# A change to a kernel

A Trainium2 kernel in raw Bass. Each change is traced through the code before it is run; then its result is given, and at the end why.

## The inputs

From the reference program:

~~~python
kernel_name = 'mk_seq_preln_d1_jaxref_r4_0ed402'
~~~

The reference program's inputs, by name, type and shape:

~~~text
L0_attn_x: float32 [4, 1024, 256]
L0_attn_Wq: float32 [256, 256]
L0_attn_bq: float32 [256]
L0_attn_Wk: float32 [256, 256]
L0_attn_bk: float32 [256]
L0_attn_Wv: float32 [256, 256]
L0_attn_bv: float32 [256]
L0_attn_Wo: float32 [256, 256]
L0_attn_bo: float32 [256]
L0_ffn_norm_weight: float32 [256]
L0_ffn_gate_weight: bfloat16 [8, 256]
L0_ffn_gate_bias: bfloat16 [8]
L0_ffn_mlp1_weight: bfloat16 [8, 512, 256]
L0_ffn_mlp1_bias: bfloat16 [8, 512]
L0_ffn_mlp2_weight: bfloat16 [8, 256, 256]
L0_ffn_mlp2_bias: bfloat16 [8, 256]
~~~

## The kernel

This version passes the check below. Parts that the changes do not touch are left out, as marked.

~~~python
from contextlib import ExitStack
import concourse.bass as bass
from concourse import mybir
FP32 = mybir.dt.float32
FP32R = mybir.dt.float32r
BF16 = mybir.dt.bfloat16
INT32 = mybir.dt.int32
ALU = mybir.AluOpType
ACT = mybir.ActivationFunctionType
AX_X = mybir.AxisListType.X
P = 128
B, L, E = 4, 1024, 256
H, HD = 16, 16
NE, TOPK, FI = 8, 2, 256
LIMIT, ALPHA, EPS = 7.0, 1.702, 1e-5
CT = E // P
TT = L // P
HG = 4
NG = H // HG
KT = L // P
STEPS = NG * KT
C = 512
NCH = L // C
TC = C // P
NF = 2 * NE
SROWS = 6 * HD
MROWS = 2
VW = HD + 1
SCALE = HD ** -0.5
SAFE_SCORE = 60.0
PRODUCTS = ((0, 3), (1, 2), (2, 1))
def looped(value):
    return not isinstance(value, int)
def block_kernel(nc, x, wqk, bqk, wv, bv, wo, bo, nw, gate, gate_b, w1, b1, w2, b2, rope, ident_in, heads_in, rank_in, ones_in,
                 out, safe_score=SAFE_SCORE):
    AT = {"x_in": 0, "stats1": 2, "rstd1": 3, "xn": 5, "xT0": 7, "xT1": 8, "qk0": 10, "qk1": 16, "qk2": 22, "qk3": 30,
# ... lines 37 to 41 left out
    PREP = {}
    POST = {}
    EXPERTS = {}
    def place(table, half, *stages):
        table.setdefault(divmod(half, 2), []).extend(stages)
    for st in ("x_in", "stats1", "rstd1", "xn"):
# ... lines 48 to 54 left out
        for st in ("rope", "part1", "length", "part2", "part3"):
# ... lines 56 to 58 left out
    for st in ("x1_in", "x1_b", "stats2", "rstd2", "xc", "ss", "ms", "rrms", "nf", "nfT", "logits", "gates1", "etop",
               "gates2", "combT"):
# ... lines 61 to 71 left out
        h, after = (FFN0 + (i * 3 // 2 * 2 if PAIRED else 3 * i) for i in (f, f + 1))
        for st, off in (("tanh", TANH), ("hidden", HIDDEN), ("w2", W2AT), ("lo", LO)):
            place(EXPERTS, (after + off - 2) if off >= 2 else h + off, (st, f))
    h = FFN0 + ((NF + LAG - 1) * 3 // 2 * 2 if PAIRED else 3 * (NF + LAG - 1)) + 1
    FINAL = h // 2
    place(EXPERTS, h, ("final", 0))
    ORDER = ("down", "tanh", "hidden", "w2", "lo", "up", "final")
    for l in EXPERTS.values():
        l.sort(key=lambda e: (ORDER.index(e[0]), e[1]))
    HEAD = [("stats1", 0, 0), ("rstd1", 0, 0), ("xn", 0, 0), ("x_in", 0, 1), ("early", 0, 0), ("xT", 0, 0), ("xT", 1, 0)]
# ... lines 82 to 104 left out
    HEAD_BANKS = 4
    FILLS = ("xT", "qk", "v", "length", "wo", "nfT", "logits", "combT", "b2")
    PREP_FILLS = sum(st in FILLS for l in PREP.values() for st, _ in l)
    POST_FILLS = sum(st in FILLS for l in POST.values() for st, _ in l)
    class Beside:
        def at(self, base, b, n, prep, post):
            self.n, self.last = base, None
            if looped(base) or base:
                for step in range(STEPS):
                    for half in range(2):
                        for _ in self.stages(b, n, step, half, prep, post, False):
                            pass
                self.n = base
# ... lines 118 to 134 left out
        def head(self):
            made = []
            for st, a, n in HEAD:
                k = (self.n, made[-HEAD_BANKS] if len(made) >= HEAD_BANKS else None, True)
                if st in FILLS:
                    made.append((st, a, n))
                    self.n, self.last = self.n + 1, made[-1]
                yield st, a, 0, n, k
    ctx = ExitStack()
    with ctx:
        def sb(name, shape, dt):
            return ctx.enter_context(nc.sbuf_tensor(name, shape, dt))
        def ps(name, shape, dt):
            return ctx.enter_context(nc.psum_tensor(name, shape, dt))
        def sem(name):
            return ctx.enter_context(nc.semaphore(name))
        def scratch(name, shape, dt):
            return nc.dram_tensor(name, shape, dt, kind="Internal").ap()
# ... lines 153 to 163 left out
        nw_sb = sb("nw_sb", [P, E], FP32)
        gate_sb = sb("gate_sb", [P, CT, NE], BF16)
        gate_b_sb = sb("gate_b_sb", [P, NE], BF16)
        b1_sb = sb("b1_sb", [P, NE, 2, CT], BF16)
        b1f = sb("b1f", [P, NE, 2, CT], FP32)
        b2_sb = sb("b2_sb", [NE, E], BF16)
        b2f = sb("b2f", [NE, E], FP32)
        cos_sb = sb("cos_sb", [P, L], FP32)
        sin_sb = sb("sin_sb", [P, L], FP32)
# ... lines 173 to 175 left out
        same_head = sb("same_head", [P, P], BF16)
        rank = sb("rank", [P, NE], FP32)
        half_pow = sb("half_pow", [P, TC], FP32)
        X = sb("X", [P, TC, E], FP32)
# ... lines 180 to 187 left out
        V = sb("V", [P, KT, H, VW], FP32)
# ... lines 189 to 191 left out
        O = sb("O", [P, 2, C], FP32)
# ... lines 193 to 195 left out
        rec_c = sb("rec_c", [P, 16], FP32)
        Mt = sb("Mt", [H, MROWS, L], BF16)
        mx = sb("mx", [P, TT, H], FP32)
        X1s = sb("X1s", [P, 2, TC, E], FP32)
        xc = sb("xc", [P, 2, TC, E], BF16)
        nf = sb("nf", [P, TC, E], BF16)
        x2b = sb("x2b", [P, TC, E], BF16)
        nfT = sb("nfT", [P, CT, C], BF16)
        acc = sb("acc", [P, TC, E], FP32)
        combT = sb("combT", [NE, C], FP32)
        W1 = sb("W1", [P, 2, CT, 2 * FI], BF16)
        W2b = sb("W2b", [P, 2, CT * E], BF16)
        W2 = sb("W2", [P, 2, CT * E], FP32R)
        act_hi = sb("act_hi", [P, 2, CT, C], FP32R)
        act_lo = sb("act_lo", [P, 2, CT, C], FP32R)
        g_sb = sb("g_sb", [P, 2, C], FP32)
        l_sb = sb("l_sb", [P, 2, C], FP32)
        th_sb = sb("th_sb", [P, 2, C], FP32)
        act_sb = sb("act_sb", [P, 2, C], FP32)
        st1, st2 = sb("st1", [P, TC, 6], FP32), sb("st2", [P, TC, 6], FP32)
        mv1, mv2 = sb("mv1", [P, TC, 2], FP32), sb("mv2", [P, TC, 2], FP32)
        var1, rstd1, var2, rstd2, ss, ms, rrms, top1, top2, pickm, dtop, etop, w_1, w_2 = (
            sb(n, [P, TC], FP32) for n in ("var1", "rstd1", "var2", "rstd2", "ss", "ms", "rrms", "top1", "top2",
                                           "pickm", "dtop", "etop", "w_1", "w_2"))
        sqs = sb("sqs", [P, E], FP32)
        nsq = sb("nsq", [P, 2, 4], FP32)
        nsq2 = sb("nsq2", [P, 2], FP32)
        nsqa = sb("nsqa", [P, 2], FP32)
        bound = sb("bound", [P, 1], FP32)
        exact_flag = sb("exact_flag", [P, B], INT32)
        lgb = sb("lgb", [P, TC, NE], BF16)
        lgt, pick, oh1, oh2, lg2, comb, combh = (
            sb(n, [P, TC, NE], FP32) for n in ("lgt", "pick", "oh1", "oh2", "lg2", "comb", "combh"))
        S = ps("S", [P, 2, 2 * C], FP32)
        OP = ps("OP", [P, C], FP32)
        A = ps("A", [P, C], FP32)
        BB = ps("BB", [P, C], FP32)
        D = ps("D", [P, C], FP32)
        c_ld, c_late, c_set, c_set2, passed = (sem(n) for n in ("c_ld", "c_late", "c_set", "c_set2", "passed"))
        d_full = sem("d_full")
        x_ld, stat1, aggr1, var1_s, rstd1_s, xn_s, xnT_s = (
            sem(n) for n in ("x_ld", "stat1", "aggr1", "var1_s", "rstd1_s", "xn_s", "xnT_s"))
        qk_b, qk_sw, qk_cos, qk_sin, qk_rot, qk_p1, qk_sq, qk_r1, qk_p2, qk_p3 = (
            sem(n) for n in ("qk_b", "qk_sw", "qk_cos", "qk_sin", "qk_rot", "qk_p1", "qk_sq", "qk_r1", "qk_p2", "qk_p3"))
        scr_w = [sem("scr_w0"), sem("scr_w1")]
        nrm_red, nsq_s, nsqa_s, bound_s, flag_s = (sem(n) for n in ("nrm_red", "nsq_s", "nsqa_s", "bound_s", "flag_s"))
        vn_s, v_s = sem("vn_s"), sem("v_s")
        ex_ld = [sem("ex_ld0"), sem("ex_ld1")]
        ex_mm, ex_red, ex_t, m_set, m_w, m_zero = (sem(n) for n in ("ex_mm", "ex_red", "ex_t", "m_set", "m_w", "m_zero"))
        st_ld = [sem("st_ld0"), sem("st_ld1")]
        s_done, exp_done, av_done = sem("s_done"), sem("exp_done"), sem("av_done")
        o_ev, o_w, o_r, sum_r, rec_s, rec_w, rec_r, on_s = (
            sem(n) for n in ("o_ev", "o_w", "o_r", "sum_r", "rec_s", "rec_w", "rec_r", "on_s"))
        x1_ld, x1_b, x1_s, stat2, aggr2, var2_s, rstd2_s, xc_s, ss_s, ms_s, rrms_s, nf_s, nfT_s = (
            sem(n) for n in ("x1_ld", "x1_b", "x1_s", "stat2", "aggr2", "var2_s", "rstd2_s", "xc_s", "ss_s", "ms_s",
                             "rrms_s", "nf_s", "nfT_s"))
        gating, dtop_s, etop_s, comb_s, combT_s, acc_s = (
            sem(n) for n in ("gating", "dtop_s", "etop_s", "comb_s", "combT_s", "acc_s"))
        w1_ld, w2_ld = [sem("w1_ld0"), sem("w1_ld1")], [sem("w2_ld0"), sem("w2_ld1")]
        w2_s, m1_mm, g_s, l_s, th_s, t1_s, act_s, hi_s, lo_s, m2_mm, m2_ev = (
            sem(n) for n in ("w2_s", "m1_mm", "g_s", "l_s", "th_s", "t1_s", "act_s", "hi_s", "lo_s", "m2_mm", "m2_ev"))
        cb_s, fo_s, x2_s, out_w = sem("cb_s"), sem("fo_s"), sem("x2_s"), sem("out_w")
        N_LOADS, N_LATE = 6, 11
        N_CONST_SET2 = 5
        STACK = 16 * (2 * len(PRODUCTS) + 1)
        EX_STACK = 16 * 2 * len(PRODUCTS)
        GATES1, GATING = 13, 18
        PAIRS = 2 * STEPS
        x_v = x.rearrange("b (n t p) c -> (b n) p t c", p=P, t=TC)
        out_v = out.rearrange("b (n t p) c -> (b n) p t c", p=P, t=TC)
        def bank_of(filling):
            k, _, ahead = filling
            return (D, A, BB, OP)[k % HEAD_BANKS] if ahead else D
        def in_head(u):
            return not looped(u) and u < NCH
        def alone(u):
            return not looped(u) and u == B * NCH - 1
        def expert_banks(u, i):
            if alone(u):
                s_banks = [S[:, k // 2, C * (k % 2):C * (k % 2 + 1)] for k in range(4)]
                return (A[:, :], s_banks[0])[i % 2], (BB[:, :], s_banks[1])[i % 2], s_banks[2 + i % 2]
            return A[:, :], BB[:, :], D[:, :]
        def wait_apart(engine, *waits):
            for signal, value in waits:
                engine.wait_ge(signal, value)
                engine.sem_inc(passed, 1)
        FILLED0 = NCH * PREP_FILLS
        FILLED1 = FILLED0 + NCH * PREP_FILLS + POST_FILLS
        LOOP_FILLS = NCH * (PREP_FILLS + POST_FILLS)
        FILLED3 = FILLED1 + 2 * LOOP_FILLS
        FILLED4 = FILLED3 + NCH * POST_FILLS
        def run(engine, beside, stage, attend, start, turn):
# ... lines 288 to 292 left out
            def body(b, prep, base):
                beside.at(base, b - 1, NCH - 1, True, looped(b) or b >= 1)
                for n in range(NCH):
                    w = NCH * b + n
                    for s in range(STEPS):
                        def aside(place):
                            for now in beside.stages(b, n, s, place, prep, looped(b) or w >= 1, looped(b) or w >= 2):
                                stage(*now)
                        attend(b, n, s, prep, aside)
                if prep:
                    turn(b + 1)
# ... lines 304 to 308 left out
            for step in range(FINAL + 1):
                for place in range(2):
                    attend(B, 0, step, False, None, place)
                    left = (B, 0, step, place, False, True, True) if step < STEPS else (B, 1, step - STEPS, place, False, False, True)
                    for now in beside.stages(*left):
                        stage(*now)
        block = ctx.enter_context(nc.Block())
        @block.sync
        def _(sp):
# ... lines 318 to 321 left out
            late = (
# ... lines 323 to 325 left out
                (gate_sb[:, :, :], gate.rearrange("(c p) n -> p c n", p=P)),
                (gate_b_sb[:, :], gate_b[None, :].to_broadcast([P, NE])),
                (b1_sb[:, :, :, :], b1), (b2_sb[:, :], b2), (rank[:, :], rank_in[None, :].to_broadcast([P, NE])),
                (Ks[SROWS:SROWS + MROWS, :, :, :].rearrange("p s j t -> p (s j t)"), ones_in),
            )
# ... lines 331 to 344 left out
            def flag_of(b):
                return sp.value_load(exact_flag[0:1, bass.ds(b, 1)], min_val=0, max_val=1)
            def stage(st, a, bb, n, filling):
# ... lines 348 to 362 left out
                elif st == "x1_in":
                    if looped(bb) or bb:
                        sp.wait_ge(acc_s, 2 * u)
                    sp.dma_start(X1s[:, n, :, :], x_v[bass.ds(u, 1)].rearrange("o p t c -> (o p) t c")).then_inc(x1_ld, 16)
                elif st == "final":
                    sp.wait_ge(x2_s, 2 * (u + 1))
                    sp.dma_start(out_v[bass.ds(u, 1)].rearrange("o p t c -> (o p) t c"), acc[:, :, :]).then_inc(out_w, 16)
            def output_way(b, n, g, kt, place):
                u = NCH * b + n
                G = NG * u + g
# ... lines 373 to 450 left out
        def _(pe):
            mm = nc.tensor.matmul
            def read_of(st, a, u):
                return {"xT": (xnT_s, 2 * u + a + 1), "qk": (qk_b, 4 * u + a + 1), "length": (nrm_red, 4 * u + a + 1),
                        "v": (vn_s, 2 * u + a + 1), "wo": (x1_s, 2 * u + a + 1), "nfT": (nfT_s, u + 1),
                        "down": (m2_ev, 2 * (NF * u + a + 1)), "logits": (gating, GATING * u + 1), "combT": (combT_s, u + 1), "b2": (acc_s, 2 * u + a + 1)}[st]
            def stage(st, a, bb, n, filling):
# ... lines 458 to 499 left out
                elif st == "logits":
                    pe.wait_ge(nfT_s, u + 1)
                    for t in range(TC):
                        for c in range(CT):
                            last = mm(bank[:, NE * t:NE * (t + 1)], nfT[:, c, P * t:P * (t + 1)], gate_sb[:, c, :],
                                      start=c == 0, stop=c == CT - 1)
                    last.then_inc(d_full, 1)
                elif st == "combT":
                    pe.wait_ge(comb_s, 3 * (u + 1))
                    for t in range(TC):
                        last = nc.tensor.transpose(bank[0:NE, P * t:P * (t + 1)], comb[:, t, :], ident[:, :])
                    last.then_inc(d_full, 1)
                elif st == "b2":
# ... lines 513 to 517 left out
                elif st == "up":
                    expert_up(a, u)
                elif st == "down":
                    if not alone(u):
                        pe.wait_ge(*read_of(*filling[1]))
                    expert_down(a, u)
            def expert_up(f, u):
                e, it = divmod(f, 2)
                if it == 0:
                    pe.wait_ge(w1_ld[e % 2], 16 * (4 * u + e // 2 + 1))
                if f == 0:
                    pe.wait_ge(nfT_s, u + 1)
                if alone(u):
                    if f == 0:
                        pe.wait_ge(exp_done, PAIRS * B * NCH)
                    if f >= 2:
                        pe.wait_ge(g_s, NF * u + f - 1)
                elif f:
                    pe.wait_ge(g_s, NF * u + f)
                gate, linear, _ = expert_banks(u, f)
                for gl, bank in ((0, gate), (1, linear)):
                    if gl and alone(u) and f >= 2:
                        pe.wait_ge(l_s, NF * u + f - 1)
                    elif gl and not alone(u) and f:
                        pe.wait_ge(l_s, NF * u + f)
                    for c in range(CT):
                        last = mm(bank, W1[:, e % 2, c, FI * gl + P * it:FI * gl + P * (it + 1)], nfT[:, c, :],
                                  start=c == 0, stop=c == CT - 1)
                    last.then_inc(m1_mm, 1)
            def expert_down(m, u):
                e, hh = divmod(m, 2)
                if hh == 0:
                    pe.wait_ge(lo_s, NF * u + m + 2)
                    pe.wait_ge(w2_s, NE * u + e + 1)
                if alone(u) and m >= 2:
                    pe.wait_ge(m2_ev, 2 * (NF * u + m - 1))
                bank = expert_banks(u, m)[2]
                for q in range(2):
                    tok = P * (2 * hh + q)
                    for k in range(4):
                        it, part = k // 2, (act_hi, act_lo)[k % 2]
                        last = mm(bank[:, E * q:E * (q + 1)], part[:, e % 2, it, tok:tok + P], W2[:, e % 2, E * it:E * (it + 1)],
                                  start=k == 0, stop=k == 3)
                last.then_inc(m2_mm, 1)
            def scores(b, n, s, j2):
                g, kt = divmod(s, KT)
                u = NCH * b + n
                if j2 == 0 and kt == 0:
                    pe.wait_ge(st_ld[g % 2], STACK * (2 * u + g // 2 + 1))
                if s or n or looped(b) or b:
                    pe.wait_ge(exp_done, PAIRS * u + 2 * s + j2 - 1)
                for i in range(2):
                    j = 2 * j2 + i
                    last = mm(S[:, j2, C * i:C * (i + 1)], Ks[0:SROWS + MROWS, g % 2, j, P * kt:P * (kt + 1)],
                              Qs[0:SROWS + MROWS, g % 2, j, :], start=True, stop=True)
                last.then_inc(s_done, 1)
            def values(b, n, s):
                g, kt = divmod(s, KT)
                u = NCH * b + n
                pe.wait_ge(exp_done, PAIRS * u + 2 * (s + 1))
                if n == 0 and g == 0:
                    pe.wait_ge(v_s, KT * b + kt + 1)
                if kt == 0 and (g or n or looped(b) or b):
                    pe.wait_ge(o_ev, NG * u + g)
                for j in range(HG):
                    last = mm(OP[32 * j:32 * j + VW, :], V[:, kt, HG * g + j, :], probs[:, s % 2, C * j:C * (j + 1)],
                              start=kt == 0, stop=kt == KT - 1)
                last.then_inc(av_done, 1)
            def attend(b, n, s, prep, aside, place=None):
                if aside is None:
                    return
                after = (b, n, s + 1) if s + 1 < STEPS else (b, n + 1, 0) if n + 1 < NCH else None
                if after:
                    scores(*after, 0)
                aside(0)
                if after:
                    scores(*after, 1)
                values(b, n, s)
                aside(1)
            def turn(b):
                wait_apart(pe, (flag_s, b + 1))
                flag = pe.value_load(exact_flag[0:1, bass.ds(b, 1)], min_val=0, max_val=1)
                with pe.If(flag > 0):
                    if not (isinstance(b, int) and b == 0):
                        wait_apart(pe, (exp_done, NCH * PAIRS * b))
                    for n in range(NCH):
# ... lines 604 to 627 left out
        def _(act):
            def stage(st, a, bb, n, filling):
                k, bank = filling[0], bank_of(filling)
                u = NCH * bb + n
                if st == "xT" and a == 0:
                    act.wait_ge(d_full, k + 1)
                    nc.scalar.copy(xnT[:, 0, :], bank[:, :]).then_inc(xnT_s, 1)
                elif st == "qk":
                    act.wait_ge(d_full, k + 1)
                    if looped(u) or u or a >= 2:
                        act.wait_ge(qk_sw, 4 * u + a - 1)
                        act.wait_ge(qk_cos, 4 * u + a - 1)
                    nc.scalar.activation(qb[:, a % 2, :], bank[:, :], ACT.Identity, bias=bqk_sb[:, a:a + 1]).then_inc(qk_b, 1)
                elif st == "part1":
                    act.wait_ge(qk_rot, 4 * u + a + 1)
                    if looped(u) or u or a >= 2:
                        act.wait_ge(scr_w[a % 2], 32 * u + 16 * (a // 2))
                    nc.scalar.copy(parts[:, a % 2, 0, :], rot[:, a % 2, :]).then_inc(qk_p1, 1)
                    if looped(u) or u or a:
                        act.wait_ge(nrm_red, 4 * u + a)
                    nc.scalar.activation(sq[:, :], rot[:, a % 2, :], ACT.Square).then_inc(qk_sq, 1)
                elif st == "part2":
                    act.wait_ge(qk_r1, 4 * u + a + 1)
                    nc.scalar.copy(parts[:, a % 2, 1, :], sw[:, a % 2, :]).then_inc(qk_p2, 1)
                elif st == "ss":
                    for t in range(TC):
                        act.wait_ge(xc_s, TC * u + t + 1)
                        if t:
                            act.wait_ge(ss_s, TC * u + t)
                        nc.scalar.activation(sqs[:, :], xc[:, n, t, :], ACT.Square, accum_out=ss[:, t:t + 1]).then_inc(ss_s, 1)
                elif st == "nfT":
                    act.wait_ge(d_full, k + 1)
                    nc.scalar.copy(nfT[:, :, :].rearrange("p c t -> p (c t)"), bank[:, :].bitcast(BF16)).then_inc(nfT_s, 1)
                elif st == "etop":
                    act.wait_ge(dtop_s, u + 1)
                    nc.scalar.activation(etop[:, :], dtop[:, :], ACT.Exp).then_inc(etop_s, 1)
                elif st == "hidden" and alone(u):
                    upper_half(a, u)
                elif st == "tanh":
                    act.wait_ge(g_s, NF * u + a + 1)
                    if looped(u) or u or a >= 2:
                        act.wait_ge(act_s, NF * u + a - 1)
                    nc.scalar.activation(th_sb[:, a % 2, :], g_sb[:, a % 2, :], ACT.Tanh, scale=ALPHA / 2).then_inc(th_s, 1)
                    e, it = divmod(a, 2)
                    if it == 1 and (looped(u) or e + 2 < NE or u + 1 < B * NCH):
                        wait_apart(act, (m1_mm, 4 * NE * u + 4 * (e + 1)), (w2_s, NE * u + e + 1))
                        load_expert((e + 2) % NE)
            def upper_half(a, u):
                e, it = divmod(a, 2)
                act.wait_ge(act_s, NF * u + a + 1)
                if e >= 2:
                    act.wait_ge(m2_mm, NF * u + 2 * (e - 1))
                nc.scalar.copy(act_hi[:, e % 2, it, :], act_sb[:, a % 2, :]).then_inc(hi_s, 1)
            def load_expert(e):
                act.dma_start(W1[:, e % 2, :, :], w1[e]).then_inc(w1_ld[e % 2], 16)
                act.dma_start(W2b[:, e % 2, :], w2[e]).then_inc(w2_ld[e % 2], 16)
            def exps(b, n, s, j2):
                u = NCH * b + n
                act.wait_ge(s_done, PAIRS * u + 2 * s + j2 + 1)
                if j2 == 0 and (s >= 2 or n or looped(b) or b):
                    act.wait_ge(av_done, STEPS * u + s - 1)
                nc.scalar.activation(probs[:, s % 2, 2 * C * j2:2 * C * (j2 + 1)], S[:, j2, :], ACT.Exp,
                                     scale=SCALE).then_inc(exp_done, 1)
            def take_output(b, n, g):
                G = NG * (NCH * b + n) + g - 1
                act.wait_ge(av_done, KT * (G + 1))
                if looped(G) or G >= 2:
                    act.wait_ge(o_w, 16 * (G - 1))
                nc.scalar.copy(O[:, (g - 1) % 2, :], OP[:, :]).then_inc(o_ev, 1)
            def attend(b, n, s, prep, aside, place=None):
                g, kt = divmod(s, KT)
                if kt == 0 and (g or n or looped(b) or b) and (aside is not None or (g, place) == (0, 0)):
                    take_output(b, n, g)
                if aside is None:
                    return
                if n == 0 and s == 0:
                    exps(b, 0, 0, 0)
                    exps(b, 0, 0, 1)
                after = (b, n, s + 1) if s + 1 < STEPS else (b, n + 1, 0) if n + 1 < NCH else None
                if after:
                    exps(*after, 0)
# ... lines 709 to 711 left out
                aside(1)
            act.wait_ge(c_ld, 16 * N_LOADS)
            for slot in range(2):
                load_expert(slot)
            run(act, Beside(), stage, attend, lambda: None, lambda b: None)
        @block.gpsimd
        def _(pool):
            tt = nc.gpsimd.tensor_tensor
            def stage(st, a, bb, n, filling):
                k, bank = filling[0], bank_of(filling)
                u = NCH * bb + n
                if st == "early":
                    pool.wait_ge(c_ld, 16 * N_LOADS)
                elif st == "rstd1":
                    pool.wait_ge(var1_s, u + 1)
                    tt(rstd1[:, :], var1[:, :], half_pow[:, :], ALU.pow).then_inc(rstd1_s, 1)
                elif st == "rope":
                    cols, q = slice(C * n, C * (n + 1)), a % 2
                    if not in_head(u):
                        pool.wait_ge(qk_b, 4 * u + a + 1)
                        pool.wait_ge(qk_r1, 4 * u + a - 1)
                        pool.wait_ge(qk_sq, 4 * u + a - 1)
                        tt(rot[:, q, :], qb[:, q, :], cos_sb[:, cols], ALU.mult).then_inc(qk_cos, 1)
                    pool.wait_ge(qk_sw, 4 * u + a + 1)
                    tt(sw[:, q, :], sw[:, q, :], sin_sb[:, cols], ALU.mult).then_inc(qk_sin, 1)
                    if not in_head(u):
                        pool.wait_ge(qk_cos, 4 * u + a + 1)
                        pool.wait_ge(qk_sin, 4 * u + a + 1)
                        tt(rot[:, q, :], rot[:, q, :], sw[:, q, :], ALU.add).then_inc(qk_rot, 1)
                elif st == "length":
                    pool.wait_ge(qk_p1, 4 * u + a + 1)
                    tt(sw[:, a % 2, :], rot[:, a % 2, :], parts[:, a % 2, 0, :], ALU.subtract).then_inc(qk_r1, 1)
                elif st == "guard" and n == NCH - 1:
                    wait_apart(pool, (nsq_s, bb + 1))
                    nc.gpsimd.partition_all_reduce(nsqa[:, :], nsq2[:, :], P, bass.bass_isa.ReduceOp.max).then_inc(nsqa_s, 1)
                elif st == "x1_b":
                    wait_apart(pool, (x1_ld, 16 * (u + 1)))
                    tt(X1s[:, n, :, :], X1s[:, n, :, :], bo_sb[:, None, :].to_broadcast([P, TC, E]), ALU.add).then_inc(x1_b, 1)
                elif st == "rstd2":
                    pool.wait_ge(var2_s, u + 1)
                    tt(rstd2[:, :], var2[:, :], half_pow[:, :], ALU.pow).then_inc(rstd2_s, 1)
                elif st == "rrms":
                    pool.wait_ge(ms_s, u + 1)
                    tt(rrms[:, :], ms[:, :], half_pow[:, :], ALU.pow).then_inc(rrms_s, 1)
                elif st == "w2":
                    e, it = divmod(a, 2)
                    if it == 0:
                        wait_apart(pool, (w2_ld[e % 2], 16 * (4 * u + e // 2 + 1)))
                        if looped(u) or u or e >= 2:
                            wait_apart(pool, (m2_mm, NF * u + 2 * (e - 1)))
                        nc.gpsimd.tensor_scalar(W2[:, e % 2, :], W2b[:, e % 2, :], 1.0, 1.0, ALU.mult, ALU.mult).then_inc(w2_s, 1)
                elif st == "lo":
                    e, it = divmod(a, 2)
                    if looped(u) or u or e >= 2:
                        pool.wait_ge(m2_mm, NF * u + 2 * (e - 1))
                    pool.wait_ge(hi_s, NF * u + a + 1)
                    tt(act_lo[:, e % 2, it, :], act_sb[:, a % 2, :], act_hi[:, e % 2, it, :].bitcast(FP32),
                       ALU.subtract).then_inc(lo_s, 1)
            def attend(b, n, s, prep, aside, place=None):
                g, kt = divmod(s, KT)
                if kt == 5 and place in (None, 0) and g % 2 == 0 and s < STEPS \
                        and not (isinstance(b, int) and b == 0 and n == 0 and g == 0):
                    u, c = (NCH * b + n, 0) if g else (NCH * b + n - 1, 1)
                    if b is not B or g == 0:
                        pool.wait_ge(rec_r, 64 * (NG * u + 2 * (c + 1)))
                        pool.wait_ge(o_r, 64 * (NG * u + 2 * (c + 1)))
                        tt(Op[:, c, :], Op[:, c, :], rec_b[:, :], ALU.mult).then_inc(on_s, 1)
                if aside is not None:
                    aside(0)
                    aside(1)
            pool.wait_ge(c_set, 1)
            run(pool, Beside(), stage, attend, lambda: pool.wait_ge(c_late, 16 * N_LATE), lambda b: None)
        @block.vector
        def _(dve):
            v = nc.vector
            def norm_stats(src, st, mv, var, stat_s, aggr_s, var_s, u):
                for t in range(TC):
                    v.bn_stats(st[:, t, :], src[:, t, :]).then_inc(stat_s, 1)
                for t in range(TC):
                    wait_apart(dve, (stat_s, TC * u + t + 1))
                    v.bn_aggr(mv[:, t, :], st[:, t, :]).then_inc(aggr_s, 1)
                dve.wait_ge(aggr_s, TC * (u + 1))
                v.tensor_scalar(var[:, :], mv[:, :, 1], EPS, None, ALU.add).then_inc(var_s, 1)
            def stage(st, a, bb, n, filling):
                k, bank = filling[0], bank_of(filling)
# ... lines 797 to 801 left out
                elif st == "weights":
# ... lines 803 to 805 left out
                    v.tensor_copy(b1f[:, :, 0, :], b1_sb[:, :, 0, :]).then_inc(c_set2, 1)
                    v.tensor_scalar(b1f[:, :, 1, :], b1_sb[:, :, 1, :], 1.0, None, ALU.add).then_inc(c_set2, 1)
                    v.tensor_copy(b2f[:, :], b2_sb[:, :]).then_inc(c_set2, 1)
                    dve.wait_ge(c_set2, N_CONST_SET2)
# ... lines 810 to 812 left out
                elif st == "xn":
                    dve.wait_ge(rstd1_s, u + 1)
                    for t in range(TC):
                        v.tensor_scalar(xn[:, t, :], X[:, t, :], mv1[:, t, 0:1], rstd1[:, t:t + 1],
                                        ALU.subtract, ALU.mult).then_inc(xn_s, 1)
                elif st == "xT" and a == 1:
                    dve.wait_ge(d_full, k + 1)
                    v.tensor_copy(xnT[:, 1, :], bank[:, :]).then_inc(xnT_s, 1)
                elif st == "rope":
                    wait_apart(dve, (qk_b, 4 * u + a + 1), *([(qk_p3, 4 * u + a - 1)] if looped(u) or u or a >= 2 else []))
                    v.stream_shuffle(sw[:, a % 2, :], qb[:, a % 2, :], [r ^ HG for r in range(32)]).then_inc(qk_sw, 1)
                    if in_head(u):
                        dve.wait_ge(qk_b, 4 * u + a + 1)
                        if u or a >= 2:
                            dve.wait_ge(qk_r1, 4 * u + a - 1)
                            dve.wait_ge(qk_sq, 4 * u + a - 1)
                        v.tensor_tensor(rot[:, a % 2, :], qb[:, a % 2, :], cos_sb[:, C * n:C * (n + 1)], ALU.mult).then_inc(qk_cos, 1)
                elif st == "sum":
                    dve.wait_ge(qk_cos, 4 * u + a + 1)
                    dve.wait_ge(qk_sin, 4 * u + a + 1)
                    v.tensor_tensor(rot[:, a % 2, :], rot[:, a % 2, :], sw[:, a % 2, :], ALU.add).then_inc(qk_rot, 1)
                elif st == "part3":
                    dve.wait_ge(qk_p2, 4 * u + a + 1)
# ... lines 836 to 843 left out
                elif st == "flag" and n == NCH - 1:
                    dve.wait_ge(nsqa_s, bb + 1)
                    v.tensor_tensor(bound[:, :], nsqa[:, 0:1], nsqa[:, 1:2], ALU.mult).then_inc(bound_s, 1)
                    dve.wait_ge(bound_s, bb + 1)
                    v.tensor_scalar(exact_flag[:, bass.ds(bb, 1)], bound[:, :],
                                    (safe_score / SCALE) ** 2 / 1.05 if safe_score > 0 else -1.0, None, ALU.is_gt).then_inc(flag_s, 1)
                elif st == "v":
                    if n == 0 and a == 0 and (looped(bb) or bb):
# ... lines 852 to 854 left out
                    v.tensor_tensor(Vn[:, t:t + 2, :, :], bank[:, :].rearrange("p (t h d) -> p t h d", t=2, h=H),
                                    bv_sb[:, :].rearrange("p (h d) -> p h d", h=H)[:, None, :, :].to_broadcast([P, 2, H, HD]),
                                    ALU.add).then_inc(vn_s, 1)
                elif st == "wo":
                    dve.wait_ge(x1_b, u + 1)
                    dve.wait_ge(d_full, k + 1)
                    xh = X1s[:, n, 2 * a:2 * a + 2, :].rearrange("p t c -> p (t c)")
                    v.tensor_tensor(xh, bank[:, :], xh, ALU.add).then_inc(x1_s, 1)
                elif st == "stats2":
                    dve.wait_ge(x1_s, 2 * (u + 1))
                    norm_stats(X1s[:, n], st2, mv2, var2, stat2, aggr2, var2_s, u)
                elif st == "xc":
                    dve.wait_ge(rstd2_s, u + 1)
                    for t in range(TC):
                        v.tensor_scalar(xc[:, n, t, :], X1s[:, n, t, :], mv2[:, t, 0:1], rstd2[:, t:t + 1],
                                        ALU.subtract, ALU.mult).then_inc(xc_s, 1)
                elif st == "ms":
                    dve.wait_ge(ss_s, TC * (u + 1))
                    v.tensor_scalar(ms[:, :], ss[:, :], 1.0 / E, EPS, ALU.mult, ALU.add).then_inc(ms_s, 1)
                elif st == "nf":
                    dve.wait_ge(rrms_s, u + 1)
                    for t in range(TC):
                        v.scalar_tensor_tensor(nf[:, t, :], xc[:, n, t, :], rrms[:, t:t + 1], nw_sb[:, :],
                                               ALU.mult, ALU.mult).then_inc(nf_s, 1)
                elif st == "logits":
                    dve.wait_ge(d_full, k + 1)
                    v.tensor_tensor(lgb[:, :, :], bank[:, 0:TC * NE].rearrange("p (t e) -> p t e", e=NE),
                                    gate_b_sb[:, None, :].to_broadcast([P, TC, NE]), ALU.add).then_inc(gating, 1)
                elif st == "gates1":
                    gates1(u)
                elif st == "gates2":
                    gates2(u)
                elif st == "combT":
                    dve.wait_ge(d_full, k + 1)
                    v.tensor_copy(combT[:, :], bank[0:NE, :]).then_inc(combT_s, 1)
                elif st == "b2":
                    dve.wait_ge(d_full, k + 1)
                    if looped(u) or u:
                        dve.wait_ge(out_w, 16 * u)
                    v.tensor_copy(acc[:, 2 * a:2 * a + 2, :].rearrange("p t c -> p (t c)"), bank[:, :]).then_inc(acc_s, 1)
                elif st in ("up", "hidden", "down"):
                    expert(st, a, u)
                elif st == "final":
                    final(u, n)
            def chain(u, k):
                done = [k]
                def link(ins):
                    done[0] += 1
                    ins.then_inc(gating, 1)
                    dve.wait_ge(gating, GATING * u + done[0])
                    return done[0]
                return link
            def over_experts(x):
                return x[:, :, None].to_broadcast([P, TC, NE])
            def gates1(u):
                link = chain(u, 1)
                def first_of(onehot, logits, top):
                    link(v.reduce_max(top[:, :], logits, AX_X))
                    link(v.tensor_tensor(pick[:, :, :], logits, over_experts(top), ALU.is_equal))
                    link(v.tensor_tensor(pick[:, :, :], pick[:, :, :], rank[:, None, :].to_broadcast([P, TC, NE]), ALU.mult))
                    link(v.reduce_max(pickm[:, :], pick[:, :, :], AX_X))
                    return link(v.tensor_tensor(onehot[:, :, :], pick[:, :, :], over_experts(pickm), ALU.is_equal))
                dve.wait_ge(gating, GATING * u + 1)
                link(v.tensor_copy(lgt[:, :, :], lgb[:, :, :]))
                first_of(oh1, lgt[:, :, :], top1)
                link(v.scalar_tensor_tensor(lg2[:, :, :], oh1[:, :, :], -3.0e38, lgt[:, :, :], ALU.mult, ALU.add))
                assert first_of(oh2, lg2[:, :, :], top2) == GATES1
                v.tensor_tensor(dtop[:, :], top2[:, :], top1[:, :], ALU.subtract).then_inc(dtop_s, 1)
            def gates2(u):
                link = chain(u, GATES1)
                dve.wait_ge(etop_s, u + 1)
                link(v.tensor_scalar(w_2[:, :], etop[:, :], 1.0, None, ALU.add))
                link(v.reciprocal(w_1[:, :], w_2[:, :]))
                link(v.tensor_tensor(w_2[:, :], w_1[:, :], etop[:, :], ALU.mult))
                link(v.tensor_tensor(oh1[:, :, :], oh1[:, :, :], over_experts(w_1), ALU.mult))
                assert link(v.tensor_tensor(oh2[:, :, :], oh2[:, :, :], over_experts(w_2), ALU.mult)) == GATING
                v.tensor_tensor(comb[:, :, :], oh1[:, :, :], oh2[:, :, :], ALU.add).then_inc(comb_s, 1)
                dve.wait_ge(comb_s, 3 * u + 1)
                v.tensor_scalar(combh[:, :, :], comb[:, :, :], 0.5, None, ALU.mult).then_inc(comb_s, 2)
            def expert(st, f, u):
                e, it = divmod(f, 2)
                q, n = f % 2, NF * u + f
                gate, linear, output = expert_banks(u, f)
                if st == "up":
                    dve.wait_ge(m1_mm, 2 * n + 1)
                    if looped(u) or u or f >= 2:
                        dve.wait_ge(act_s, n - 1)
                    v.tensor_scalar(g_sb[:, q, :], gate, b1f[:, e, 0, it:it + 1], LIMIT, ALU.add, ALU.min).then_inc(g_s, 1)
                    dve.wait_ge(m1_mm, 2 * n + 2)
                    v.tensor_scalar(l_sb[:, q, :], linear, b1f[:, e, 1, it:it + 1], 1.0 - LIMIT, ALU.add, ALU.max).then_inc(l_s, 1)
                if st == "down":
                    dve.wait_ge(m2_mm, n + 1)
                    if f == 0:
                        dve.wait_ge(acc_s, 2 * (u + 1))
                    else:
                        dve.wait_ge(m2_ev, 2 * n)
                    for i in range(2):
                        t = 2 * it + i
                        v.scalar_tensor_tensor(acc[:, t, :], output[:, E * i:E * (i + 1)], combh[:, t, e:e + 1], acc[:, t, :],
                                               ALU.mult, ALU.add).then_inc(m2_ev, 1)
                if st == "hidden":
                    dve.wait_ge(th_s, n + 1)
                    v.scalar_tensor_tensor(th_sb[:, q, :], th_sb[:, q, :], 1.0, g_sb[:, q, :], ALU.add, ALU.mult).then_inc(t1_s, 1)
                    dve.wait_ge(t1_s, n + 1)
                    dve.wait_ge(l_s, n + 1)
                    if looped(u) or u or f >= 2:
                        dve.wait_ge(lo_s, n - 1)
                    v.scalar_tensor_tensor(act_sb[:, q, :], l_sb[:, q, :], 1.0 + LIMIT, th_sb[:, q, :],
                                           ALU.min, ALU.mult).then_inc(act_s, 1)
                    if not alone(u):
                        dve.wait_ge(act_s, n + 1)
                        if looped(u) or u or e >= 2:
                            dve.wait_ge(m2_mm, NF * u + 2 * (e - 1))
                        v.tensor_copy(act_hi[:, e % 2, it, :], act_sb[:, q, :]).then_inc(hi_s, 1)
            def final(u, n):
                accv, x1v = (t[:, :, :].rearrange("p t c -> p (t c)") for t in (acc, X1s[:, n]))
                cb, xcv = (t[:, :, :].rearrange("p t c -> p (t c)") for t in (x2b, xc[:, n]))
                dve.wait_ge(m2_ev, 2 * NF * (u + 1))
                v.tensor_copy(cb, accv).then_inc(cb_s, 1)
                dve.wait_ge(cb_s, u + 1)
                v.tensor_tensor(cb, cb, xcv, ALU.add).then_inc(fo_s, 1)
                dve.wait_ge(fo_s, u + 1)
                for hf in range(2):
                    r = slice(C * hf, C * (hf + 1))
                    v.tensor_tensor(accv[:, r], x1v[:, r], cb[:, r], ALU.add).then_inc(x2_s, 1)
            def move_v(b, kt):
                if looped(b) or b >= 0:
                    dve.wait_ge(av_done, NCH * STEPS * b + NCH * STEPS - KT + kt + 1)
                dve.wait_ge(vn_s, 4 * (b + 2))
                v.tensor_copy(V[:, kt, :, 0:HD], Vn[:, kt, :, :]).then_inc(v_s, 1)
            def attend(b, n, s, prep, aside, place=None):
                g, kt = divmod(s, KT)
                first = isinstance(b, int) and b == 0 and n == 0 and g == 0
                if b is not B or g == 0:
                    G = NG * (NCH * b + n) + g - 1
                    if kt == 3 and not first and place in (None, 0):
                        dve.wait_ge(sum_r, 64 * (G + 1))
                        v.reciprocal(rec_c[:, :], sums_c[:, :]).then_inc(rec_s, 1)
                if aside is not None:
                    if n == NCH - 1 and g == NG - 1 and kt and prep:
                        move_v(b, kt - 1)
                    aside(0)
                    aside(1)
            def turn(b):
                move_v(b - 1, KT - 1) if looped(b) or b else [move_v(-1, kt) for kt in range(KT)]
                wait_apart(dve, (flag_s, b + 1))
                flag = dve.value_load(exact_flag[0:1, bass.ds(b, 1)], min_val=0, max_val=1)
                with dve.If(flag > 0):
# ... lines 1003 to 1007 left out
                    wait_apart(dve, (ex_t, b + 1))
                    if not (isinstance(b, int) and b == 0):
                        wait_apart(dve, (m_w, 16 * b))
                    v.tensor_scalar(Mt[:, 0, :], S[0:H, 0, :], -1.0, None, ALU.mult).then_inc(m_set, 1)
                    wait_apart(dve, (m_set, 2 * b + 1))
                    v.scalar_tensor_tensor(Mt[:, 1, :], S[0:H, 0, :], -1.0, Mt[:, 0, :], ALU.mult, ALU.subtract).then_inc(m_set, 1)
                with dve.If(flag < 1):
                    dve.sem_inc(m_set, 2)
# ... lines 1016 to 1019 left out
def layouts(np, d):
# ... lines 1021 to 1023 left out
    wq, wk, bq, bk = (by_channel(w) for w in (wq, wk, f("L0_attn_bq"), f("L0_attn_bk")))
    w1 = f("L0_ffn_mlp1_weight").reshape(NE, CT, P, 2, CT, P)
    w2 = f("L0_ffn_mlp2_weight").reshape(NE, E, CT, P)
    b1 = f("L0_ffn_mlp1_bias").reshape(NE, CT, P, 2)
    return {
        "x": f("L0_attn_x"),
# ... lines 1030 to 1038 left out
        "ones_in": np.ones((MROWS, 2 * HG * L), dtype=f("L0_ffn_gate_weight").dtype),
        "w1": w1.transpose(0, 5, 4, 3, 1, 2).reshape(NE, P, CT, 2 * FI),
        "b1": b1.transpose(2, 0, 3, 1),
        "w2": w2.transpose(0, 3, 2, 1),
# ... lines 1043 to 1057 left out
def kernel(**inputs):
# ... lines 1059 to 1063 left out
    for name, a in {**layouts(_np, inputs), **constants(_np)}.items():
        a = _np.ascontiguousarray(a)
        arrays[f"in_{name}"] = a
        args[name] = nc.dram_tensor(f"in_{name}", a.shape, mybir.dt.from_np(a.dtype), kind="ExternalInput").ap()
    args["out"] = nc.dram_tensor("out_0", (B, L, E), FP32, kind="ExternalOutput").ap()
# ... lines 1069 to 1072 left out
~~~

## The check

Each version is built for the chip and then run in the instruction-level simulator with its race detector on. The run must end, and the outputs must be finite and agree with the reference within bounds. A version can fail by a data race, a semaphore race, a deadlock, NaN or inf, wrong values, a read of memory that it has not written, or a refusal by the build. The simulator fills memory that was never written with NaN and refuses most reads of bytes that still belong to an earlier tile.

## Change 1, to the kernel above

~~~diff
--- before.py
+++ after.py
@@ -211,6 +211,7 @@
         g_sb = sb("g_sb", [P, 2, C], FP32)
         l_sb = sb("l_sb", [P, 2, C], FP32)
         th_sb = sb("th_sb", [P, 2, C], FP32)
+        weighted = sb("weighted", [P, 2, E], FP32)
         act_sb = sb("act_sb", [P, 2, C], FP32)
         st1, st2 = sb("st1", [P, TC, 6], FP32), sb("st2", [P, TC, 6], FP32)
         mv1, mv2 = sb("mv1", [P, TC, 2], FP32), sb("mv2", [P, TC, 2], FP32)
@@ -254,6 +255,7 @@
         w1_ld, w2_ld = [sem("w1_ld0"), sem("w1_ld1")], [sem("w2_ld0"), sem("w2_ld1")]
         w2_s, m1_mm, g_s, l_s, th_s, t1_s, act_s, hi_s, lo_s, m2_mm, m2_ev = (
             sem(n) for n in ("w2_s", "m1_mm", "g_s", "l_s", "th_s", "t1_s", "act_s", "hi_s", "lo_s", "m2_mm", "m2_ev"))
+        m2_wt, m2_add = sem("m2_wt"), sem("m2_add")
         cb_s, fo_s, x2_s, out_w = sem("cb_s"), sem("fo_s"), sem("x2_s"), sem("out_w")
         N_LOADS, N_LATE = 6, 11
         N_CONST_SET2 = 5
@@ -551,6 +553,7 @@
                     pe.wait_ge(w2_s, NE * u + e + 1)
                 if alone(u) and m >= 2:
                     pe.wait_ge(m2_ev, 2 * (NF * u + m - 1))
+                    pe.wait_ge(m2_wt, m - 1)
                 bank = expert_banks(u, m)[2]
                 for q in range(2):
                     tok = P * (2 * hh + q)
@@ -661,6 +664,8 @@
                 elif st == "etop":
                     act.wait_ge(dtop_s, u + 1)
                     nc.scalar.activation(etop[:, :], dtop[:, :], ACT.Exp).then_inc(etop_s, 1)
+                elif st == "down" and alone(u):
+                    weighted_tile(a, u)
                 elif st == "hidden" and alone(u):
                     upper_half(a, u)
                 elif st == "tanh":
@@ -678,6 +683,13 @@
                 if e >= 2:
                     act.wait_ge(m2_mm, NF * u + 2 * (e - 1))
                 nc.scalar.copy(act_hi[:, e % 2, it, :], act_sb[:, a % 2, :]).then_inc(hi_s, 1)
+            def weighted_tile(m, u):
+                e, hh = divmod(m, 2)
+                act.wait_ge(m2_mm, NF * u + m + 1)
+                if m >= 2:
+                    act.wait_ge(m2_add, m - 1)
+                nc.scalar.activation(weighted[:, m % 2, :], expert_banks(u, m)[2][:, E:2 * E], ACT.Copy,
+                                     scale=combh[:, 2 * hh + 1, e:e + 1]).then_inc(m2_wt, 1)
             def load_expert(e):
                 act.dma_start(W1[:, e % 2, :, :], w1[e]).then_inc(w1_ld[e % 2], 16)
                 act.dma_start(W2b[:, e % 2, :], w2[e]).then_inc(w2_ld[e % 2], 16)
@@ -753,6 +765,14 @@
                 elif st == "rrms":
                     pool.wait_ge(ms_s, u + 1)
                     tt(rrms[:, :], ms[:, :], half_pow[:, :], ALU.pow).then_inc(rrms_s, 1)
+                elif st == "down" and alone(u):
+                    if a == 0:
+                        pool.wait_ge(acc_s, 2 * (u + 1))
+                    else:
+                        pool.wait_ge(m2_add, a)
+                    pool.wait_ge(m2_wt, a + 1)
+                    t = 2 * (a % 2) + 1
+                    tt(acc[:, t, :], acc[:, t, :], weighted[:, a % 2, :], ALU.add).then_inc(m2_add, 1)
                 elif st == "w2":
                     e, it = divmod(a, 2)
                     if it == 0:
@@ -948,10 +968,10 @@
                         dve.wait_ge(acc_s, 2 * (u + 1))
                     else:
                         dve.wait_ge(m2_ev, 2 * n)
-                    for i in range(2):
+                    for i in range(1 if alone(u) else 2):
                         t = 2 * it + i
                         v.scalar_tensor_tensor(acc[:, t, :], output[:, E * i:E * (i + 1)], combh[:, t, e:e + 1], acc[:, t, :],
-                                               ALU.mult, ALU.add).then_inc(m2_ev, 1)
+                                               ALU.mult, ALU.add).then_inc(m2_ev, 2 if alone(u) else 1)
                 if st == "hidden":
                     dve.wait_ge(th_s, n + 1)
                     v.scalar_tensor_tensor(th_sb[:, q, :], th_sb[:, q, :], 1.0, g_sb[:, q, :], ALU.add, ALU.mult).then_inc(t1_s, 1)
@@ -970,6 +990,8 @@
                 accv, x1v = (t[:, :, :].rearrange("p t c -> p (t c)") for t in (acc, X1s[:, n]))
                 cb, xcv = (t[:, :, :].rearrange("p t c -> p (t c)") for t in (x2b, xc[:, n]))
                 dve.wait_ge(m2_ev, 2 * NF * (u + 1))
+                if alone(u):
+                    dve.wait_ge(m2_add, NF)
                 v.tensor_copy(cb, accv).then_inc(cb_s, 1)
                 dve.wait_ge(cb_s, u + 1)
                 v.tensor_tensor(cb, cb, xcv, ALU.add).then_inc(fo_s, 1)
~~~

### Trace

1. The hunks in order.
- `weighted` is a new SBUF buffer [P, 2, E] FP32, 2 KiB per partition.
- `m2_wt` and `m2_add` are new semaphores.
- `expert_down` on PE adds a wait on `m2_wt` for `alone(u)` and m >= 2.
- The ACT `stage` gains "down" for the last unit, which calls `weighted_tile`.
- `weighted_tile` reads columns E:2E of the output bank and a `combh` column, writes `weighted[:, m % 2, :]` and increments `m2_wt`.
- The Pool `stage` gains "down" for the last unit, adding `weighted` into `acc[:, 2*(a%2)+1, :]` and incrementing `m2_add`.
- DVE "down" runs one trip instead of two when alone, and increments `m2_ev` by 2.
- `final` waits for `m2_add` at NF when alone.

2. `alone(u)` holds for u == B * NCH - 1 = 7 only, and u must be a plain integer. Each down (m, hh) fills one bank. `expert_banks(7, m)[2]` is `s_banks[2 + m % 2]`, so even m uses S[:, 1, 0:512] and odd m uses S[:, 1, 512:1024]. Each is 512 FP32, exactly one 2 KiB bank. PE writes columns 0:256 for q = 0 and 256:512 for q = 1, then increments `m2_mm` once on the last matmul.

3. Is every tile of `acc` still covered? DVE does t = 2*it, so 0 or 2, from columns 0:E. ACT and Pool do t = 1 or 3, from columns E:2E with `combh[:, 2 * hh + 1, e:e + 1]`. Before the change, i = 1 used the same tile, columns and weight. The sum is product plus accumulator in FP32, so values agree. The tiles of `acc` are disjoint between DVE and Pool.

4. `m2_ev` counts. Before u = 7 it stands at 2 * 16 * 7 = 224. Down 0 raises it to 226 with one increment of 2, down 1 to 228, and down 15 to 256. DVE waits `2 * n` for f >= 1: at f = 1, n = 113, the value 226 is met by down 0. `final` waits 2 * 16 * 8 = 256, and down 15 meets it.

5. Reuse of the output bank. PE down 2 waits `m2_ev` 2 * (112 + 1) = 226, meaning DVE finished down 0, and `m2_wt` 1, meaning ACT finished down 0. Down 7 waits 236 and 6, both from down 5. Down 15 waits 252 and 14, both from down 13. Each reader of the bank is covered before the next write.

6. Reuse of `weighted`. ACT at m = 2 waits `m2_add` 1, Pool's down 0, before rewriting slot 0. At m = 15 it waits 14, Pool's down 13. Pool reads slot a % 2 only after `m2_wt` a + 1. Writer and reader alternate correctly, and no byte is read before ACT writes it.

7. Pool on `acc`. At a = 0 it waits `acc_s` 2 * 8 = 16, so both "b2" copies have landed. At later a it waits `m2_add` a, which completes its previous add. Down 0 writes t = 1, down 1 writes t = 3, down 2 rewrites t = 1 after `m2_add` 2. `final` waits `m2_add` 16 before `v.tensor_copy(cb, accv)`, so the DVE read is ordered.

8. Does ACT read `combh` before DVE wrote it? For m = 0 and 1 ACT waits only `m2_mm`. PE's "combT" waits `comb_s` at 3 * (u + 1) = 24, which includes the increment of 2 on the `combh` write. DVE "down" f = 0 waits `acc_s` 16, so "b2" must precede it in the shared order, and the PE matmuls of "down" follow. The order reaches ACT through `m2_mm`.

9. Operands. ACT reads PSUM FP32 and writes SBUF FP32; the scale is a [P, 1] FP32 SBUF operand, a form the ScalarE page of the Trainium skill describes. Pool touches only SBUF. DVE keeps one PSUM tensor input. The rules for these engines are met. The space total cannot be formed because several buffers are left out.

10. Can the new blocking "down" stages on ACT and Pool close a cycle? PE down m with hh = 0 waits `lo_s` at m + 2, produced by Pool "lo" m + 1. Pool now waits at down m for `m2_wt`, hence `m2_mm`. If "lo" m + 1 stood in the same place as down m, `ORDER` would sort "down" first and Pool would block itself. The same holds for ACT's "hidden" stage. The values of `LAG`, `LO`, `HIDDEN`, `W2AT` and the placement of "down" are left out. No cycle follows from printed lines; two other new waits, `m2_wt` m - 1 and `m2_add` m - 1, point at stage m - 2. This place stays open and the verdict does not rest on it.

11. Which engines touch one output bank together? DVE down m has `dve.wait_ge(m2_mm, n + 1)`, plus `m2_ev` 2 * n from its own previous down. ACT down m has `act.wait_ge(m2_mm, NF * u + m + 1)`, the same value, plus `m2_add` m - 1. For m = 0 both wait for `m2_mm` 113. DVE then reads S[:, 1, 0:256] and ACT reads S[:, 1, 256:512]. Is there any order between these reads? DVE waits nothing from ACT or Pool about down m, and ACT waits nothing about `m2_ev` of down m. Neither `m2_wt` nor `m2_add` is waited by DVE before `final`.

12. The reads are in disjoint columns, so no byte is shared. The bank is nevertheless the same, and all 128 partitions, hence all four quadrants, are the same. The Trainium skill's page "PSUM — Partial Sum Buffer" says two engines on one bank and quadrant at the same time collide, that ScalarE read against VectorE read counts, disjoint columns included, and that the colliding readers mostly get wrong data. The hazard repeats for m = 1, 2, up to 15. The two-engine split of one bank is new: the old loop gave both halves to DVE, and the wait structure there needed no ACT order.

13. Weighing. Counters, slots, `acc` and `combh` close. The possible queue cycle of step 10 depends on unseen placements. The unordered ACT and DVE reads of one PSUM bank are certain from the printed waits from down 0 on. The remaining doubt is whether the detector counts two reads as a bank conflict. The forecast is a PSUM bank conflict between `weighted_tile` and the DVE `scalar_tensor_tensor` of the same down.

Verdict before the run: it fails with a data race (chance of passing: 42 in 100).

### Result

The version failed with a data race.

~~~text
PsumBankConflict: PSUM bank conflict (core 0): DVE READ(S) and the earlier Activation READ(S) both use PSUM bank 2, partitions 0-31, and nothing orders them: the earlier instruction is Activation instruction #965 and engine DVE is only synchronized with Activation instructions through #963.
Prior Instruction I-11561 : ACT Activation wait:S[m2_mm]>=113 out=[dt.float32@weighted_set:[[512, 128], [1, 256]]] in=[dt.float32@S_set+1280:[[2048, 128], [1, 256]], 0, dt.float32@combh_set+8:[[32, 128], [1, 1]], 0] func=ActivationFunctionType.Copy  update:S[m2_wt]++1
Current Instruction I-17463 : DVE TensorScalarPtr out=[dt.float32@acc_set:[[1024, 128], [1, 256]]] in=[dt.float32@S_set+1024:[[2048, 128], [1, 256]], dt.float32@combh_set:[[32, 128], [1, 1]], dt.float32@acc_set:[[1024, 128], [1, 256]]] op0=AluOpType.mult reverse0=False op1=AluOpType.add reverse1=False apply_transpose=False is_tensor_scalar_addr=False is_scalar_tensor_tensor=True is_tensor_tensor_scan=False negate_second_output=False  update:S[m2_ev]+=2
~~~

## Trying a fix

Steps 11 and 12 found it. `S_set+1024` and `S_set+1280` are the halves of down 0's bank 2, read by DVE and Activation #965 with nothing between them. `weighted_tile` needs a wait for the same down's `m2_ev`, which leaves both engines their halves.

~~~diff
--- before.py
+++ after.py
@@ -687,4 +687,5 @@
                 e, hh = divmod(m, 2)
                 act.wait_ge(m2_mm, NF * u + m + 1)
+                act.wait_ge(m2_ev, 2 * (NF * u + m + 1))
                 if m >= 2:
                     act.wait_ge(m2_add, m - 1)
~~~

ACT down m now waits for `m2_ev` at 2 * (112 + m + 1), 226 to 256, met by DVE's down m. The next increment follows DVE's own wait on the counted ones, and PE still waits for both readers. DVE's down needs nothing from ACT's same down, so no cycle shows. ACT having passed `m2_mm` 113 suggests step 10's placement holds for the first pair. Later pairs and left-out placements remain the risk, along with a hidden second fault. Chance of passing: 85 in 100.

The patched version passed the check.

The run confirms that ordering ACT's read after DVE's ends the conflict, and that the added wait closes no cycle; the patched version was not run on a chip. The patch cures the fault. It gives up the overlap of the two reads within one down, while ACT's down m may still overlap DVE's down m + 1 in the other bank. PE's `m2_ev` wait for m >= 2 now follows from its `m2_wt` wait.

## Why change 1 failed

The rule that decides the case comes from the checker's message and the Trainium skill's PSUM page: two engines must not use one bank and quadrant at the same time, even to read disjoint columns. Before the change DVE alone read the output bank, so queue order kept its two reads apart.

A chip would be harmed whenever the reads overlap: that page reports `PSUM_COLLISION` and mostly wrong data for a ScalarE read against a VectorE read. Overlap is likely, since one increment releases both; not run on a chip.

The trace in hindsight. The forecast was right, and steps 11 and 12 decided it.

Recounted: `m2_ev` 224 before u = 7, 226 and 228 after downs 0 and 1, 256 at the end; PE thresholds 236 and 6 for down 7, 252 and 14 for down 15. These counts hold.

The result settles step 13's doubt: the checker does count two reads as a bank conflict. Step 10's possible queue cycle is answered too. The patched version keeps every blocking "down" stage of ACT and Pool, has one wait more than the failing version, and ends. Step 8 leans on the unseen order of "combT", "b2" and "down". In the patched version the wait on `m2_ev` orders ACT's read of `combh` after DVE's write directly, so that run does not test the route through PE alone.

To carry over. When the evacuation of a PSUM tile is shared between ScalarE and VectorE, compare bank and quadrant rather than columns. If nothing orders the two reads, as when both engines wait only for the same matmul, keep them in different banks or different quadrants, or order one read after the other.
